# A change to a kernel

A Trainium2 kernel in raw Bass. Each change is traced through the code before it is run; then its result is given, and at the end why.

## The inputs

The reference program's inputs, by name, type and shape:

~~~text
L0_attn_x: float32 [4, 512, 256]
L0_attn_Wq: float32 [256, 512]
L0_attn_Wk: float32 [256, 128]
L0_attn_Wv: float32 [256, 128]
L0_attn_Wo: float32 [512, 256]
L0_attn_lambda_q1: float32 [16]
L0_attn_lambda_k1: float32 [16]
L0_attn_lambda_q2: float32 [16]
L0_attn_lambda_k2: float32 [16]
L0_attn_gn_w: float32 [512]
L0_attn_gn_b: float32 [512]
L0_ffn_router_w: float32 [8, 256]
L0_ffn_w_gate_up: float32 [8, 256, 1024]
L0_ffn_w_down: float32 [8, 512, 256]
L0_ffn_shared_gate_up: float32 [256, 1024]
L0_ffn_shared_down: float32 [512, 256]
~~~

## The kernel

This version passes the check below. Parts that the changes do not touch are left out, as marked.

~~~python
from contextlib import ExitStack
import numpy as np
import concourse.bass as bass
from concourse import mybir
F32 = mybir.dt.float32
BF16 = mybir.dt.bfloat16
I32 = mybir.dt.int32
ALU = mybir.AluOpType
ACT = mybir.ActivationFunctionType
AX = mybir.AxisListType
P = 128
B, T, D = 4, 512, 256
H, KV, DH = 16, 4, 16
HS = 2 * H
DV = 2 * DH
QT = T // P
DC = D // P
SLOTS = 6
QPART = (0, 0, 0, 1, 1, 2)
KPART = (0, 1, 2, 0, 1, 0)
KROWS = SLOTS * DH
MROWS = KROWS + 2
LAMBDA_INIT = 0.2
EPS = 1e-5
NEG = -1e30
BEGUN = 1
NP = 4
E, F = 8, 512
NTOK = B * QT
NROUTE = NTOK + E - 1
LOOPED = (NROUTE - 2) // 2
WUP = DC * 2 * F
WEXP = WUP + F // P * D
class Chain:
    def __init__(self, eng, sem):
        self.eng, self.sem, self.n = eng, sem, 0
    def link(self, ins):
        self.n += 1
        ins.then_inc(self.sem, 1)
        self.eng.wait_ge(self.sem, self.n)
STEPS = [(qt, g, kt) for qt in range(QT) for g in range(KV) for kt in range(qt + 1)]
NSTEP = len(STEPS)
NUNIT = QT * KV
DIAG = [n for n, (qt, g, kt) in enumerate(STEPS) if kt == qt]
def banks(qt):
    per = max(1, QT // (qt + 1))
    return [list(range(i, i + per)) for i in range(0, HS, per)]
NBANK = [len(banks(qt)) for qt in range(QT)]
FIRST_ST = [min(n for n, s in enumerate(STEPS) if s[0] == qt) for qt in range(QT)]
LAST_ST = [max(n for n, s in enumerate(STEPS) if s[0] == qt) for qt in range(QT)]
def spread(count, lo, hi):
    at = {}
    for i in range(count):
        at.setdefault(lo + i * (hi - lo) // count, []).append(i)
    return at
def bank_table(first):
    at = {}
    here = [(2, 0, 8), (3, 8, 19)] if first else [(3, 3, 19)]
    for back, rows in ((0, here), (-1, [(0, 19, 22), (1, 22, 28), (2, 28, 40)])):
        for qt, lo, hi in rows:
            for n, idx in spread(NBANK[qt], lo, hi).items():
                at.setdefault(n, []).extend((qt, i, back) for i in idx)
    return at
BANKS_FIRST, BANKS_LATER = bank_table(True), bank_table(False)
def banks_at(b, n):
    return [x for x in (BANKS_LATER if b else BANKS_FIRST).get(n, []) if x[2] == 0 or b < B - 1]
TASKS = {n: [] for n in range(NSTEP)}
# ... lines 68 to 75 left out
PER_TILE = ("turn", "project", "x2", "retake", "logits")
SHARED = [(name, fc) for fc in range(F // P) for name in ("shared_gate", "shared_up")] + [("shared_down", t) for t in range(QT)]
# ... lines 78 to 82 left out
TASKS[3].extend([("sum_squares", 2, 1), ("sum_squares", 3, 1)])
TASKS[4].append(("var", 0, 1))
TASKS[36].append(("residual", 0, 0))
TASKS[20].append(("bias", 0, 0))
for _qt in range(QT):
    for _i, _name in enumerate(PER_TILE):
        TASKS[6 + 5 * _qt + _i].append((_name, _qt, 1))
TASKS[27].append(("top", 0, 1))
TASKS[27].append(("gate", 0, 1))
for _i, (_name, _arg) in enumerate(SHARED):
    TASKS[28 + _i].append((_name, _arg, 1))
HEAD = [("v", 0, 0), ("prep", 0, 0), ("prep", 1, 0), ("banks", (0, 0, 8), 0), ("mt", 0, 0)]
for _k in range(6):
    HEAD += [("banks", (1, 16 * _k // 6, 16 * (_k + 1) // 6), 0), ("prep", 2 + _k, 0)]
HEAD.append(("mt", 1, 0))
BOUNDARY = [("v", 0, 0), ("norm", NUNIT - 1, 1), ("sum", QT - 1, 1)]
TAIL = [(_name, _arg, 1 if _name.startswith("late") else 0) for _name, _arg in (
    ("norm", NUNIT - 1), ("sum", QT - 1), ("late_gate", 0), ("late_up", 0), ("mean", 0), ("late_gate", 1), ("late_up", 1), ("square", 0),
    ("tail_turn", 0), ("tail_turn", 1), ("tail_turn", 2), ("sum_squares", 0), ("sum_squares", 1), ("sum_squares", 2), ("sum_squares", 3),
    ("late_gate", 2), ("late_up", 2), ("var", 0), ("tail_turn", 3), ("late_gate", 3), ("late_up", 3),
    ("tail_project", 0), ("late_down", 0), ("tail_project", 1), ("x2", 0), ("retake", 0), ("late_down", 1), ("tail_project", 2), ("x2", 1),
    ("logits", 0), ("retake", 1), ("late_down", 2), ("tail_project", 3), ("x2", 2), ("logits", 1), ("retake", 2), ("late_down", 3),
    ("x2", 3), ("logits", 2), ("retake", 3), ("logits", 3), ("top", 0), ("gate", 0))]
MISC_TASKS = ("v", "mt", "norm", "mean", "var", "turn", "project", "tail_project", "retake", "logits",
              "shared_gate", "shared_up", "shared_down", "bias")
ONCE = (("bias", 0), ("mt", 2))
def tasks_at(n, ahead, post):
    return [t for t in TASKS[n] if (t[2] == 0 and not (t[:2] in ONCE and post)) or (t[2] < 0 and ahead)
            or (t[2] > 0 and post and (ahead or t[:2] not in SHARED))]
def body_tasks(ahead, post):
    return [t for n in range(NSTEP) for t in tasks_at(n, ahead, post)]
NEAR_TASKS = ("v", "mt", "norm")
def is_near(name):
    return name in NEAR_TASKS
def near_count(tasks):
    return sum(is_near(t[0]) for t in tasks)
FIRST, TURN = HEAD + body_tasks(True, False), BOUNDARY + body_tasks(True, True)
NEAR_HEAD, NEAR_TURN = near_count(FIRST), near_count(TURN)
RING = 3
ST_HEAD, ST_PREP = 8, 8
ST_TURN = ST_PREP + 2 * NSTEP
def turned_maxima(b, qt, back):
    tasks, before = (FIRST, 0) if b == 0 else (TURN, NEAR_HEAD + (b - 1) * NEAR_TURN)
    return before + near_count(tasks[:tasks.index(("mt", qt, back)) + 1])
PREP = [("cos", 0), ("sin", 0), ("even", 0), ("odd", 0), ("cos", 1), ("sin", 1), ("rest", 0), ("even", 1), ("odd", 1),
        ("cos", 2), ("low", 0), ("sin", 2), ("rest", 1), ("even", 2), ("odd", 2), ("low", 1), ("rest", 2), ("low", 2)]
PREP_AT = {k: i for i, k in enumerate(PREP)}
PREP_DONE = {k: i + 1 for i, k in enumerate(PREP)}
NPREP = len(PREP)
HIGH_WRITES, REST_WRITES, START_REST = 3, 3, 5
PREP_FIRST = [-4, -4, -3, -3, -2, -1, -1, 0, 1, 2, 3, 4, 4, 5, 5, 6, 7, 8]
PREP_LATER = [0, 1, 2, 3, 4, 4, 5, 5, 6, 7, 8, 8, 9, 9, 10, 11, 12, 13]
def prep_step(b, what, pair):
    return (PREP_LATER if b else PREP_FIRST)[PREP_AT[(what, pair)]]
HALF = QT // 2
START = [(what, pair, 0) for what, pair in (
    ("cos", 0), ("sin", 0), ("even", 0), ("odd", 0), ("cos", 1), ("sin", 1), ("even", 1), ("odd", 1), ("rest", 0),
    ("cos", 2), ("sin", 2), ("even", 2), ("odd", 2), ("rest", 1), ("low", 0), ("rest", 2), ("low", 1))]
START += [("cos", 0, 1), ("sin", 0, 1), ("low", 2, 0)]
START += [(what, pair, 1) for what, pair in (
    ("even", 0), ("odd", 0), ("cos", 1), ("sin", 1), ("even", 1), ("odd", 1), ("rest", 0),
    ("cos", 2), ("sin", 2), ("even", 2), ("odd", 2), ("rest", 1), ("low", 0), ("rest", 2), ("low", 1), ("low", 2))]
START_DONE = {op: i + 1 for i, op in enumerate(START)}
START_CASTS = [(part, pair, half) for half in range(2) for part, pair in ((0, 0), (0, 1), (1, 0), (0, 2), (1, 1), (1, 2))]
def start_cast(part, pair, half):
    return [c for c in START_CASTS if c[0] == part].index((part, pair, half)) + 1
def build(nc, x, wqk, wv, wo, lams, gnw, gnb, cos_d, sin_d, ident_d, mask_d,
          router, w_up, w_down, s_up, s_down, counts_d, tokens_d, spare_d, out):
    q_parts = nc.dram_tensor("q_parts", (B, 3, QT, 2, DH // 2, 16, 2, P), BF16, kind="Internal").ap()
    k_parts = nc.dram_tensor("k_parts", (B, 3, 2, DH // 2, 16, QT, P), BF16, kind="Internal").ap()
    mrows = nc.dram_tensor("max_rows", (B, QT, 2 * HS, P), BF16, kind="Internal").ap()
    gated_rows = nc.dram_tensor("gated_rows", (B, T, D), F32, kind="Internal").ap()
    sorted_rows = nc.dram_tensor("sorted_rows", (NROUTE * P, D), F32, kind="Internal").ap()
    token_rows = nc.dram_tensor("token_rows", ((NTOK + NROUTE) * P, D), F32, kind="Internal").ap()
    slot_tokens = nc.dram_tensor("slot_tokens", (NROUTE * P, 1), I32, kind="Internal").ap()
    ctx = ExitStack()
    with ctx:
        def sb(name, shape, dt=F32):
            return ctx.enter_context(nc.sbuf_tensor(name, shape, dt))
        def sem(name):
            return ctx.enter_context(nc.semaphore(name))
        w_exp = sb("w_exp", [P, E * WEXP])
        work = sb("work", [P, 11264])
        class Place:
            def __init__(self, tensor):
                self.tensor, self.at = tensor, 0
            def take(self, columns, dt=F32):
                a = self.tensor[:, self.at:self.at + columns]
                self.at += columns
                return a if dt == F32 else a.bitcast(dt)
        early = Place(w_exp)
        raw = early.take(3 * 2 * T).rearrange("p (a h t) -> p a h t", a=3, h=2)
        q_mine = early.take(2 * 3 * T, BF16).rearrange("p (h s q a t) -> p h s q a t", h=2, s=3, q=QT, a=2)
        k_mine = early.take(3 * T, BF16).rearrange("p (s h q t) -> p s h q t", h=2, s=3, q=QT)
        q_stack = early.take(QT * HS * P // 2, BF16).rearrange("p (q r t) -> p q r t", q=QT, r=HS)
        k_stack = early.take(2 * QT * KV * P, BF16).rearrange("p (u r q t) -> p u r q t", u=2, q=QT, r=2 * KV)
        probs = early.take(NP * 2 * T).rearrange("p (n s t) -> p n s t", n=NP, s=2)
        zT = early.take(4 * P).rearrange("p (c t) -> p c t", c=4)
        assert early.at <= E * WEXP and 2 * WEXP <= 3 * 2 * T + 3 * 3 * T
        mine = Place(work)
        att = mine.take(QT * H * DV).rearrange("p (q h d) -> p q h d", q=QT, h=H)
        dev = mine.take(QT * H * DV).rearrange("p (q h d) -> p q h d", q=QT, h=H)
        sq = mine.take(QT * H * DV).rearrange("p (q h d) -> p q h d", q=QT, h=H)
# ... lines 186 to 235 left out
        before = sb("before", [P, P], BF16)
# ... lines 237 to 281 left out
        s_ps = ctx.enter_context(nc.psum_tensor("s_ps", [P, 2, T], F32))
        wide_ps = ctx.enter_context(nc.psum_tensor("wide_ps", [P, 4, T], F32))
        st_ps, far = wide_ps[:, 0:RING], wide_ps[:, RING]
        up_ps = wide_ps[:].rearrange("p (u h) t -> p u h t", u=2)
        pv_ps = ctx.enter_context(nc.psum_tensor("pv_ps", [P, T], F32))
        misc = ctx.enter_context(nc.psum_tensor("misc", [P, T], F32))
# ... lines 288 to 390 left out
        NCONST = 10
        def raw_q(pair, qs):
            return raw[:, pair].rearrange("p h (q t) -> p h q t", q=QT)[:, :, qs]
        def part_of(pair, s, qs):
            return k_mine[:, s, :, qs] if pair == 2 else q_mine[:, :, s, qs, pair]
        def prepare(eng, what, pair, rotated, qs):
            ts = slice(qs.start * P, qs.stop * P)
            X = raw[:, pair, :, ts]
# ... lines 399 to 410 left out
        ALL = slice(0, QT)
        HALVES = (slice(0, HALF), slice(HALF, QT))
        def st_at(b, n, s):
            return ST_HEAD + b * ST_TURN + (ST_PREP if b < B - 1 else 0) + 2 * n + s + 1
        def st_bank(v):
            return st_ps[:, (v - 1) % RING]
        def prep_slot(b, k):
            return k + 1 if b is None else ST_HEAD + b * ST_TURN + k + 1
        class Count:
            def __init__(self):
                self.n = 0
            def next(self):
                self.n += 1
                return self.n
        def store_q(engine, nb, first, end, qs, written):
            for h in range(2):
                if qs == ALL:
                    engine.dma_start(q_parts[nb, first:end, :, h].rearrange("s q j r a t -> (j r) (s q) (a t)"),
                                     q_mine[:, h, first:end].rearrange("p s q a t -> p (s q) (a t)")).then_inc(written, 16)
                    continue
                for s in range(first, end):
                    engine.dma_start(q_parts[nb, s, qs, h].rearrange("q j r a t -> (j r) q (a t)"),
                                     q_mine[:, h, s, qs].rearrange("p q a t -> p q (a t)")).then_inc(written, 16)
        def store_k(engine, nb, first, end, qs, written):
            engine.dma_start(k_parts[nb, first:end, :, :, :, qs].rearrange("s h j r q t -> (j r) (s h) (q t)"),
                             k_mine[:, first:end, :, qs].rearrange("p s h q t -> p (s h) (q t)")).then_inc(written, 16)
        @block.sync
        def _(sp):
            def load_x(b):
                sp.dma_start(xin[:], x[b].rearrange("(n p) d -> p n d", p=P)).then_inc(x_loaded, 16)
# ... lines 441 to 453 left out
            def load_rest():
                sp.dma_start(wo_sb[:], wo.rearrange("(c p) m -> p c m", p=P)).then_inc(wo_loaded, 16)
                sp.dma_start(w_sh[:, 0:WUP].rearrange("p (c n) -> p c n", c=DC), s_up.rearrange("(c p) n -> p c n", p=P)).then_inc(shared_loaded, 16)
                sp.dma_start(w_sh[:, WUP:WEXP].rearrange("p (c n) -> p c n", c=F // P), s_down.rearrange("(c p) n -> p c n", p=P)).then_inc(shared_loaded, 16)
                sp.dma_start(tokens[:], tokens_d).then_inc(tokens_ready, 16)
                sp.dma_start(slot_tokens, spare_d).then_inc(tokens_ready, 16)
                sp.wait_ge(zero_ready, 1)
                sp.dma_start(sorted_rows.rearrange("(n p) d -> p n d", p=P), zero_row.unsqueeze(1).to_broadcast([P, NROUTE, D])).then_inc(zeroed, 16)
            def load_q(b, qt, parts=(0, 1, 2)):
                for s in range(SLOTS):
                    if QPART[s] in parts:
                        sp.dma_start(q_stack[s * DH:(s + 1) * DH, qt],
                                     q_parts[b, QPART[s], qt].rearrange("h j r a t -> (h j) (r a t)")).then_inc(q_loaded[qt], 16)
            def load_k(b, parts, qs, loaded):
                for s in range(SLOTS):
                    if KPART[s] in parts:
                        sp.dma_start(k_stack[s * DH:(s + 1) * DH, b % 2, :, qs],
                                     k_parts[b, KPART[s], :, :, 0:2 * KV, qs].rearrange("h j r q t -> (h j) r (q t)")).then_inc(loaded, 16)
            def max_rows(b, qt, fills):
                sp.wait_ge(near_done, fills)
                sp.dma_start(mrows[b, qt], mT[:, qt % 2, :]).then_inc(max_stored, 16)
                sp.wait_ge(max_stored, (b * QT + qt + 1) * 16)
                sp.dma_start(q_stack[KROWS:MROWS, qt, :, :],
                             mrows[b, qt].rearrange("(m r) t -> m r t", m=2)).then_inc(max_loaded[qt], 16)
            def load_residual(b):
                if b > 0:
                    sp.wait_ge(x2_done, b * QT)
                sp.dma_start(xres[:], x[b].rearrange("(n p) d -> p n d", p=P)).then_inc(xres_loaded, 16)
            def load_experts(first, end):
                for e in range(first, end):
                    w = w_exp[:, e * WEXP:(e + 1) * WEXP]
                    sp.dma_start(w[:, 0:WUP].rearrange("p (c n) -> p c n", c=DC), w_up[e].rearrange("(c p) n -> p c n", p=P)).then_inc(experts_loaded, 16)
                    sp.dma_start(w[:, WUP:WEXP].rearrange("p (c n) -> p c n", c=F // P), w_down[e].rearrange("(c p) n -> p c n", p=P)).then_inc(experts_loaded, 16)
            def store_gated(b):
                sp.wait_ge(gated_done, b + 1)
                sp.dma_start(gated_rows[b].rearrange("(n p) d -> p n d", p=P), gated_out[:]).then_inc(gated_stored, 16)
            def move_parts(b):
# ... lines 491 to 495 left out
                if nb > 1:
                    sp.wait_ge(st_full, st_at(nb - 2, NSTEP - 1, 1))
                sp.wait_ge(high_written, nb * HIGH_WRITES * 16)
                load_k(nb, (0,), ALL, k_loaded)
# ... lines 500 to 510 left out
                load_q(nb, 1, (1, 2))
            def body(b, prep, post):
                if post:
                    sp.wait_ge(st_full, st_at(b - 1, NSTEP - 1, 1))
                    load_q(b, 3)
                if not post:
                    max_rows(b, 2, turned_maxima(b, 2, 0))
                if prep:
                    move_parts(b)
                    if b + 2 < B:
                        sp.wait_ge(prep_done, (b + 1) * NPREP)
                        load_x(b + 2)
                else:
                    load_experts(0, 2)
                max_rows(b, 3, turned_maxima(b, 3, 0))
                if prep:
                    sp.wait_ge(st_full, st_at(b, LAST_ST[2], 1))
                    load_q(b + 1, 2)
                    max_rows(b + 1, 0, turned_maxima(b, 0, -1))
                if post:
                    store_gated(b - 1)
                if prep:
                    max_rows(b + 1, 1, turned_maxima(b, 1, -1))
                else:
                    sp.wait_ge(st_full, st_at(b, LAST_ST[1], 1))
                    load_experts(2, 3)
                    sp.wait_ge(st_full, st_at(b, LAST_ST[2], 1))
                    load_experts(3, 4)
                load_residual(b)
                if prep:
                    max_rows(b + 1, 2, turned_maxima(b, 2, -1))
# ... lines 542 to 570 left out
            body(B - 1, False, True)
            sp.wait_ge(pv_step, B * NSTEP)
            load_experts(4, E)
            sp.wait_ge(gated_stored, (BEGUN + B - 1) * 16)
# ... lines 575 to 579 left out
            def load_tile(i, pair, r):
                if not (isinstance(pair, int) and pair == 0):
                    sp.wait_ge(turned, i - 1)
                sp.dma_start(xe[:, r], sorted_rows[bass.ds(i * P, P), :]).then_inc(tile_loaded[r], 16)
            def routed_turn(k, r):
                load_tile(2 * k + r, k, r)
# ... lines 586 to 606 left out
        def _(pe):
            near, other = Count(), Count()
            bank = Count()
            def prep(b, k):
# ... lines 611 to 627 left out
                last.then_inc(st_full, 1)
            def score_bank(b, qt, i):
                v = bank.next()
                if v > 2:
                    pe.wait_ge(bank_done, v - 2)
                rows = banks(qt)[i]
                w = (qt + 1) * P
                keys = k_stack[:, b % 2]
                for n, hs in enumerate(rows):
                    gs = hs // 4
                    o = s_ps[:, (v - 1) % 2, n * w:(n + 1) * w]
                    nc.tensor.matmul(o, q_stack[0:KROWS, qt, hs, :], keys[0:KROWS, gs, 0:qt + 1, :], start=True, stop=False)
                    last = nc.tensor.matmul(o[:, w - P:w], identb[:], mask[:], start=False, stop=True)
                last.then_inc(bank_full, 1)
            def await_stacks(b, qt):
                pe.wait_ge(q_loaded[qt], (b + 1) * SLOTS * 16)
                if qt == 0:
                    pe.wait_ge(ones_ready, 1)
                if qt == 0 and b == 0:
                    pe.wait_ge(near_loaded, SLOTS * 16)
                if qt == (2 if b == 0 else 0):
                    pe.wait_ge(k_loaded, (b + 1) * SLOTS * 16)
            def task(name, arg, b):
                if name == "banks":
                    qt, lo, hi = arg
                    if lo == 0:
                        await_stacks(b, qt)
                    for i in range(lo, hi):
                        score_bank(b, qt, i)
                if name == "prep":
                    prep(b, arg)
# ... lines 659 to 734 left out
                elif name == "retake":
                    pe.wait_ge(x2_done, b * QT + arg + 1)
                    for ch in range(DC):
                        last = nc.tensor.transpose(here[:, ch * P:(ch + 1) * P], x2[:, b * QT + arg, ch * P:(ch + 1) * P], ident[:])
                elif name == "logits":
                    for ch in range(DC):
                        last = nc.tensor.matmul(here[:, 0:E], x2T[:, ch, arg * P:(arg + 1) * P], router_sb[:, ch, :],
                                                start=(ch == 0), stop=(ch == DC - 1))
                elif name in ("shared_gate", "shared_up"):
                    at = (F if name == "shared_up" else 0) + arg * P
                    for ch in range(DC):
                        last = nc.tensor.matmul(here[:], w_sh[:, ch * 2 * F + at:ch * 2 * F + at + P], x2T[:, ch, :],
                                                start=(ch == 0), stop=(ch == DC - 1))
                elif name == "shared_down":
                    for fc in range(F // P):
                        last = nc.tensor.matmul(here[:, 0:D], shared_hidT[:, fc, arg * P:(arg + 1) * P], w_sh[:, WUP + fc * D:WUP + (fc + 1) * D],
                                                start=(fc == 0), stop=(fc == F // P - 1))
                last.then_inc(near_full if is_near(name) else far_full, 1)
            def scores(b, n, s):
                qt, g, kt = STEPS[n]
                v = st_at(b, n, s)
                if s == 0 and n == FIRST_ST[qt]:
                    pe.wait_ge(max_loaded[qt], (b + 1) * 16)
                pe.wait_ge(st_done, v - RING)
                gs = 2 * g + s
                nc.tensor.matmul(st_bank(v), k_stack[0:MROWS, b % 2, gs, kt, :],
                                 q_stack[0:MROWS, qt, gs * 4:gs * 4 + 4, :], start=True, stop=True).then_inc(st_full, 1)
            def weigh(b, n):
                qt, g, kt = STEPS[n]
                u = qt * KV + g
                if kt == qt:
                    pe.wait_ge(diag_done, b * NUNIT + DIAG.index(n) + 1)
                else:
                    pe.wait_ge(st_done, st_at(b, n, 1))
                if kt == 0:
                    if b * NUNIT + u > 0:
                        pe.wait_ge(pv_done, b * NUNIT + u)
                for s in range(2):
                    last = nc.tensor.matmul(pv_ps[s * 64:(s + 1) * 64, :], vo[:, kt, g, :], probs[:, n % NP, s, :],
                                            start=(kt == 0), stop=(kt == qt))
                last.then_inc(pv_step, 1)
            def body(b, prep_next, post):
                if prep_next and b > 0:
                    for k in range(ST_PREP):
                        prep(b, k)
                for s in range(2):
                    scores(b, 0, s)
                scores(b, 1, 0)
                for n in range(NSTEP):
                    if n + 1 < NSTEP:
                        scores(b, n + 1, 1)
                    now = banks_at(b, n)
                    for part in (0, 1):
                        if part == 1 and n > 0:
                            weigh(b, n - 1)
                        if part == 1 and n + 2 < NSTEP:
                            scores(b, n + 2, 0)
                        for qt, i, back in (now[:(len(now) + 1) // 2], now[(len(now) + 1) // 2:])[part]:
                            if i == 0:
                                await_stacks(b - back, qt)
                            score_bank(b - back, qt, i)
                    for name, arg, back in tasks_at(n, prep_next, post):
                        task(name, arg, b - back)
                weigh(b, NSTEP - 1)
            def boundary(b):
                for name, arg, back in BOUNDARY:
                    task(name, arg, b - back)
            pe.wait_ge(ident_loaded, 16)
            for k in range(ST_PREP):
                prep(None, k)
            pe.wait_ge(consts_loaded, NCONST * 16)
            pe.wait_ge(consts_ready, 2)
            for name, arg, _ in HEAD:
                task(name, arg, 0)
            body(0, True, False)
            for b in range(1, B - 1):
                boundary(b)
                body(b, True, True)
            boundary(B - 1)
            body(B - 1, False, True)
            for name, arg, back in TAIL:
                task(name, arg, B - 1 - back)
            pe.wait_ge(near_done, near.n)
            pe.wait_ge(far_done, other.n)
            pe.wait_ge(chosen_done, 1)
            nc.tensor.matmul(misc[:, 0:NTOK * E], before[:], chosenb[:], start=True, stop=True)
            nc.tensor.matmul(misc[:, NTOK * E:2 * NTOK * E], onesb[:], chosenb[:], start=True, stop=True).then_inc(ranked, 1)
            for fc in range(F // P):
                for half, done in ((0, tail_silu), (1, tail_hid)):
                    if fc > 0:
                        pe.wait_ge(done, fc)
                    for ch in range(DC):
                        at = ch * 2 * F + half * F + fc * P
                        last = nc.tensor.matmul(s_ps[:, half], w_sh[:, at:at + P], x2T[:, ch, :], start=(ch == 0), stop=(ch == DC - 1))
                    last.then_inc(tail_full, 1)
            pe.wait_ge(tail_silu, F // P)
            pe.wait_ge(tail_hid, F // P)
            for t in range(QT):
                if t >= 2:
                    pe.wait_ge(tail_added, t - 1)
                for fc in range(F // P):
                    last = nc.tensor.matmul(s_ps[:, t % 2, 0:D], shared_hidT[:, fc, t * P:(t + 1) * P],
                                            w_sh[:, WUP + fc * D:WUP + (fc + 1) * D], start=(fc == 0), stop=(fc == F // P - 1))
                last.then_inc(tail_full, 1)
            pe.wait_ge(tail_added, QT)
            def turn_tile(pair, r):
                i = 2 * pair + r
                pe.wait_ge(tile_loaded[r], (pair + 1) * 16)
                if not (isinstance(i, int) and i == 0):
                    pe.wait_ge(turned_done, i)
                for ch in range(DC):
                    last = nc.tensor.transpose(s_ps[:, 0, ch * P:(ch + 1) * P], xe[:, r, ch * P:(ch + 1) * P], ident[:])
                last.then_inc(turned, 1)
            def up(pair, r, e):
                i = 2 * pair + r
                pe.wait_ge(turned_done, i + 1)
                if not (isinstance(i, int) and i < 2):
                    pe.wait_ge(hid_done, BEGUN + i - 1)
                for half in range(2):
                    for ch in range(DC):
                        w = w_exp[:, bass.ds(e * WEXP + ch * 2 * F + half * F, F)]
                        last = nc.tensor.matmul(up_ps[:, r, half, :], xeT[:, r, ch, :], w, start=(ch == 0), stop=(ch == DC - 1))
                last.then_inc(up_full, 1)
            def turn_hidden(pair, r):
                i = 2 * pair + r
                pe.wait_ge(hid_done, BEGUN + i + 1)
                if not (isinstance(i, int) and i == 0):
                    pe.wait_ge(hidT_done, BEGUN + i)
                for ch in range(F // P):
                    last = nc.tensor.transpose(s_ps[:, 1, ch * P:(ch + 1) * P], hid[:, r, ch * P:(ch + 1) * P], ident[:])
                last.then_inc(hid_turned, 1)
            def down(pair, r, e):
                i = 2 * pair + r
                pe.wait_ge(hidT_done, BEGUN + i + 1)
                if not (isinstance(i, int) and i < 1):
                    pe.wait_ge(down_done, BEGUN + i)
                for fc in range(F // P):
                    w = w_exp[:, bass.ds(e * WEXP + WUP + fc * D, D)]
                    last = nc.tensor.matmul(pv_ps[:, 0:D], hidT[:, r, fc, :], w, start=(fc == 0), stop=(fc == F // P - 1))
                last.then_inc(down_full, 1)
            def owner_of(i):
                return pe.value_load(owner[0:1, bass.ds(i, 1)], min_val=0, max_val=E - 1)
            pe.wait_ge(owners_done, 1)
            pe.wait_ge(experts_loaded, 2 * E * 16)
            turn_tile(0, 0)
            up(0, 0, owner_of(0))
            turn_tile(0, 1)
            def routed_turn(k, r):
                i = 2 * k + r
                static = isinstance(i, int)
                turn_hidden(k, r)
                if not (static and i + 1 >= NROUTE):
                    up(k + r, 1 - r, owner_of(i + 1))
                if not (static and i + 2 >= NROUTE):
                    turn_tile(k + 1, r)
                down(k, r, owner_of(i))
            with pe.Fori(0, LOOPED) as k:
                for r in range(2):
                    routed_turn(k, r)
            for i in range(2 * LOOPED, NROUTE):
                routed_turn(i // 2, i % 2)
        @block.scalar
        def _(act):
            near, other = Count(), Count()
            def evacuate(b, k):
                v = prep_slot(b, k)
                act.wait_ge(st_full, v)
                if b == 0 and k >= DC and k % 2 == 0:
                    act.wait_ge(start_dve, START_DONE[("low", (k - DC) // 2, 1)])
                nc.scalar.copy(xT[:, k] if k < DC else raw[:, (k - DC) // 2, (k - DC) % 2], st_bank(v)).then_inc(st_done, 1)
            def cast(nb, part, pair):
                if part == 0:
                    if pair == 0:
                        if nb == 1:
                            for half in range(2):
                                act.wait_ge(start_high_written[half], HIGH_WRITES * 16)
                                act.wait_ge(start_rest_written[half], START_REST * 16)
                        else:
                            act.wait_ge(high_written, (nb - 1) * HIGH_WRITES * 16)
                            act.wait_ge(rest_written, (nb - 1) * REST_WRITES * 16)
                    act.wait_ge(prep_done, (nb - 1) * NPREP + PREP_DONE[("odd", pair)])
                    nc.scalar.copy(part_of(pair, 0, ALL), raw_q(pair, ALL)).then_inc(high_done, 1)
                else:
                    act.wait_ge(prep_done, (nb - 1) * NPREP + PREP_DONE[("rest", pair)])
                    nc.scalar.copy(part_of(pair, 1, ALL), raw_q(pair, ALL)).then_inc(mid_done, 1)
            def casts_at(b, n):
                found = []
                for pair in range(3):
                    for part, what in ((0, "odd"), (1, "rest")):
                        if max(prep_step(b, what, pair) + 2, 0) == n:
                            found.append((PREP_AT[(what, pair)], part, pair))
                return [x[1:] for x in sorted(found)]
            def task(name, arg, b):
                if name == "square":
                    act.wait_ge(centred, b + 1)
                    if not (isinstance(b, int) and b == 0):
                        act.wait_ge(gated_stored, (BEGUN + b) * 16)
                    for qt in range(QT):
                        nc.scalar.activation(sq[:, qt], dev[:, qt], ACT.Square).then_inc(squared, 1)
                if name == "var":
                    act.wait_ge(scale_ready, b + 1)
                    for r in range(4):
                        ins = nc.scalar.activation(wo_now[:, r], wo_sb[:, r], ACT.Copy, scale=head_scale[:, r:r + 1])
                    ins.then_inc(wo_scaled, 1)
                if name == "late_gate":
                    act.wait_ge(late_full, 2 * arg + 1)
                    if arg >= 2:
                        act.wait_ge(late_hid, arg - 1)
                    nc.scalar.activation(late_silus[:, arg % 2], s_ps[:, 0], ACT.Silu).then_inc(late_silu, 1)
                if name == "tail_turn":
                    act.wait_ge(tail_turned, arg + 1)
                    nc.scalar.copy(tail_zT[:, arg], st_ps[:, arg % RING].rearrange("p (r t) -> p r t", r=4)).then_inc(tail_taken, 1)
                if name == "top":
                    act.wait_ge(top_found, b + 1)
                    nc.scalar.activation(gate[:, 0], top_now[:], ACT.Exp, scale=-1.0).then_inc(gate_exp, 1)
                if name == "prep":
                    evacuate(b, arg)
                if name not in MISC_TASKS:
                    return
                v = (near if is_near(name) else other).next()
                if name == "bias":
                    act.wait_ge(far_full, v)
                    nc.scalar.copy(gb_wo[:], far[:, 0:D]).then_inc(far_done, 1)
                    act.wait_ge(far_done, v)
                    act.sem_inc(bias_ready, 1)
                if name == "shared_gate":
                    if arg == 0:
                        act.wait_ge(gated_done, b + 1)
                    act.wait_ge(far_full, v)
                    nc.scalar.activation(shared_silu, far, ACT.Tanh, scale=0.5).then_inc(shared_tanh, 1)
                if name == "v":
                    act.wait_ge(near_full, v)
                    nc.scalar.copy(vo[:, :, :, 0:DV], misc[:].rearrange("p (t g d) -> p t g d", t=QT, g=KV)).then_inc(near_done, 1)
                elif name == "turn":
                    act.wait_ge(far_full, v)
                    nc.scalar.copy(zT[:], far.rearrange("p (r t) -> p r t", r=4)).then_inc(far_done, 1)
                elif name == "retake":
                    act.wait_ge(far_full, v)
                    nc.scalar.copy(x2T[:, :, arg * P:(arg + 1) * P], far[:, 0:D].rearrange("p (c t) -> p c t", c=DC)).then_inc(far_done, 1)
            def body(b, prep, post):
                if prep and b > 0:
                    for k in range(ST_PREP):
                        evacuate(b, k)
                for n in range(NSTEP):
                    qt, g, kt = STEPS[n]
                    for s in range(2):
                        v = st_at(b, n, s)
                        act.wait_ge(st_full, v)
                        if s == 0 and b * NSTEP + n >= NP:
                            act.wait_ge(pv_step, b * NSTEP + n + 1 - NP)
                        nc.scalar.activation(probs[:, n % NP, s], st_bank(v), ACT.Exp, scale=float(DH) ** -0.5).then_inc(st_done, 1)
                    if n >= 2:
                        finish_unit(b, n - 2)
                    for name, arg, back in tasks_at(n - 1, prep, post) if n else []:
                        task(name, arg, b - back)
                    for part, pair in casts_at(b, n) if prep else []:
                        cast(b + 1, part, pair)
                for name, arg, back in tasks_at(NSTEP - 1, prep, post):
                    task(name, arg, b - back)
                finish_unit(b, NSTEP - 1)
            def finish_unit(b, n):
                qt, g, kt = STEPS[n]
                if kt != qt:
                    return
                u = qt * KV + g
                act.wait_ge(pv_step, b * NSTEP + n + 1)
                nc.scalar.copy(ol[:, u % 2], pv_ps[:]).then_inc(pv_done, 1)
            for k in range(ST_PREP):
                evacuate(None, k)
            act.wait_ge(lam_summed, 1)
            nc.scalar.activation(lame[:], lams2[:], ACT.Exp).then_inc(lam_exp, 1)
            for part, pair, half in START_CASTS:
                act.wait_ge(start_dve, START_DONE[(("odd", "rest")[part], pair, half)])
                nc.scalar.copy(part_of(pair, part, HALVES[half]), raw_q(pair, HALVES[half])).then_inc((start_high, start_mid)[part], 1)
            qs = HALVES[1]
            act.wait_ge(start_high, start_cast(0, 1, 1))
# ... lines 1011 to 1017 left out
            for name, arg, _ in HEAD:
                task(name, arg, 0)
            def boundary(b):
                for name, arg, back in BOUNDARY:
                    task(name, arg, b - back)
            body(0, True, False)
            for b in range(1, B - 1):
# ... lines 1025 to 1028 left out
            for name, arg, back in TAIL:
                task(name, arg, B - 1 - back)
            for fc in range(F // P):
                act.wait_ge(tail_full, 2 * fc + 1)
# ... lines 1033 to 1035 left out
            def take_tile(pair, r):
                act.wait_ge(turned, 2 * pair + r + 1)
                nc.scalar.copy(xeT[:, r], s_ps[:, 0, 0:D].rearrange("p (c t) -> p c t", c=DC)).then_inc(turned_done, 1)
            def make_silu(pair, r):
                act.wait_ge(up_full, 2 * pair + r + 1)
                nc.scalar.activation(silu[:, r], up_ps[:, r, 0, :], ACT.Silu).then_inc(silu_done, 1)
            def take_hidden(pair, r):
                act.wait_ge(hid_turned, 2 * pair + r + 1)
                nc.scalar.copy(hidT[:, r], s_ps[:, 1].rearrange("p (c t) -> p c t", c=F // P)).then_inc(hidT_done, 1)
# ... lines 1045 to 1047 left out
            def routed_turn(k, r):
                i = 2 * k + r
                static = isinstance(i, int)
                take_hidden(k, r)
                if not (static and i + 1 >= NROUTE):
                    make_silu(k + r, 1 - r)
                if not (static and i + 2 >= NROUTE):
                    take_tile(k + 1, r)
            with act.Fori(0, LOOPED) as k:
# ... lines 1057 to 1066 left out
        def _(pool):
            c = Chain(pool, pool_chain)
            def prep(b, op):
# ... lines 1070 to 1084 left out
                ins.then_inc(prep_done, 1)
            def task(name, arg, b):
                if name == "residual":
                    pool.wait_ge(bias_ready, 1)
                    pool.wait_ge(xres_loaded, (b + 1) * 16)
                    nc.gpsimd.tensor_tensor(xres[:], xres[:], gb_wo[:].unsqueeze(1).to_broadcast([P, QT, D]), ALU.add).then_inc(xres_ready, 1)
                elif name == "var":
                    pool.wait_ge(att_var, b + 1)
                    c.link(nc.gpsimd.tensor_tensor(head_scale[:], head_var[:], halfneg[:].to_broadcast([P, 4]), ALU.pow))
                    nc.gpsimd.tensor_tensor(head_scale[:], head_scale[:], gw[:], ALU.mult).then_inc(scale_ready, 1)
                elif name in ("project", "tail_project"):
                    pool.wait_ge(y_var, b * QT + arg + 1)
                    nc.gpsimd.tensor_tensor(rstd[:, arg % 2:arg % 2 + 1], mv[:, arg % 2, 1:2], halfneg[:], ALU.pow).then_inc(y_rstd, 1)
            def body(b, prep_next, post):
                for what, pair in PREP if prep_next else []:
                    if prep_step(b, what, pair) < 0:
                        prep(b + 1, (what, pair))
                for n in range(NSTEP):
                    qt, g, kt = STEPS[n]
                    if kt == qt:
                        pool.wait_ge(st_done, st_at(b, n, 1))
                        pool.sem_inc(exps_taken, 1)
                        e = probs[:, n % NP].rearrange("p s (r q) -> p (s r) q", r=4)
                        nc.gpsimd.affine_select(out=e, in_=e, compare_op=ALU.is_ge, fill=0.0, base=0,
                                                pattern=[[0, 8], [1, P]], channel_multiplier=-1).then_inc(diag_done, 1)
                    if n >= 1:
                        for name, arg, back in tasks_at(n - 1, prep_next, post):
                            task(name, arg, b - back)
                    if prep_next:
                        for what, pair in PREP:
                            if prep_step(b, what, pair) == n:
                                prep(b + 1, (what, pair))
                for name, arg, back in tasks_at(NSTEP - 1, prep_next, post):
                    task(name, arg, b - back)
            c.link(nc.gpsimd.memset(halfneg[:], -0.5))
            nc.gpsimd.memset(k_stack[KROWS:P], 1.0).then_inc(ones_ready, 1)
# ... lines 1121 to 1128 left out
            for name, arg, back in TAIL:
                task(name, arg, B - 1 - back)
            pool.wait_ge(zeroed, 16)
            pool.wait_ge(slots_done, 1)
# ... lines 1133 to 1146 left out
            def final_rstd_of(g):
                pool.wait_ge(final_var, g + 1)
                nc.gpsimd.tensor_tensor(rstdf[:, g * 4:(g + 1) * 4], mvf[:, g * 4:(g + 1) * 4, 1], halfneg[:].to_broadcast([P, 4]),
                                        ALU.pow).then_inc(final_rstd, 1)
# ... lines 1151 to 1161 left out
        def _(dve):
# ... lines 1163 to 1165 left out
            def maximum(qt, i):
                v = bank.next()
                rows = banks(qt)[i]
                dve.wait_ge(bank_full, v)
                w = (qt + 1) * P
                nc.vector.tensor_reduce(out=mneg[:, qt, rows[0]:rows[-1] + 1],
                                        in_=s_ps[:, (v - 1) % 2, 0:len(rows) * w].rearrange("p (r k) -> p r k", r=len(rows)),
                                        axis=AX.X, op=ALU.max, negate=True).then_inc(bank_done, 1)
                if i == NBANK[qt] - 1:
                    dve.wait_ge(bank_done, v)
                    c.link(nc.vector.tensor_copy(msplit[:, qt % 2, 0:HS], mneg[:, qt]))
                    nc.vector.tensor_tensor(msplit[:, qt % 2, HS:2 * HS], mneg[:, qt], msplit[:, qt % 2, 0:HS],
                                            ALU.subtract).then_inc(split_done, 1)
            def task(name, arg, b, ahead=False):
                if name == "banks":
                    for i in range(arg[1], arg[2]):
# ... lines 1182 to 1184 left out
                if name == "mt":
                    dve.wait_ge(near_full, v)
                    if not (isinstance(b, int) and b == 0 and arg < 2):
                        dve.wait_ge(max_stored, (b * QT + arg - 1) * 16)
                    nc.vector.tensor_copy(mT[:, arg % 2, :], misc[0:2 * HS, 0:P // 2].bitcast(BF16)).then_inc(near_done, 1)
# ... lines 1190 to 1220 left out
                elif name == "var":
                    dve.wait_ge(far_full, v)
                    nc.vector.tensor_scalar(head_var[:], far[:, 0:4], EPS, None, ALU.add).then_inc(far_done, 1)
                    dve.wait_ge(far_done, v)
                    dve.sem_inc(att_var, 1)
                elif name in ("project", "tail_project"):
                    dve.wait_ge(far_full, v)
                    if arg == 0:
                        dve.wait_ge(xres_ready, b + 1)
                    nc.vector.tensor_tensor(y[:, arg % 2], far[:, 0:D], xres[:, arg], ALU.add).then_inc(far_done, 1)
                    dve.wait_ge(far_done, v)
                    c.link(nc.vector.bn_stats(st6[:], y[:, arg % 2]))
                    dve.sem_inc(stats_taken, 1)
                    c.link(nc.vector.bn_aggr(mv[:, arg % 2], st6[:]))
                    nc.vector.tensor_scalar(mv[:, arg % 2, 1:2], mv[:, arg % 2, 1:2], EPS, None, ALU.add).then_inc(y_var, 1)
                elif name == "x2":
                    dve.wait_ge(y_rstd, b * QT + arg + 1)
                    nc.vector.tensor_scalar(x2[:, b * QT + arg], y[:, arg % 2], mv[:, arg % 2, 0:1],
                                            rstd[:, arg % 2:arg % 2 + 1], ALU.subtract, ALU.mult).then_inc(x2_done, 1)
                elif name == "logits":
                    dve.wait_ge(far_full, v)
                    nc.vector.tensor_copy(logits[:, b * QT + arg], far[:, 0:E]).then_inc(far_done, 1)
                elif name == "late_up":
                    dve.wait_ge(late_full, 2 * arg + 2)
                    dve.wait_ge(late_silu, arg + 1)
                    nc.vector.tensor_tensor(late_hidT[:, arg], late_silus[:, arg % 2], s_ps[:, 1], ALU.mult).then_inc(late_hid, 1)
                elif name == "late_down":
                    dve.wait_ge(late_full, 2 * (F // P) + arg + 1)
                    rows = x2[:, b * QT + arg]
                    nc.vector.tensor_tensor(rows, rows, s_ps[:, arg % 2, 0:D], ALU.add).then_inc(late_added, 1)
                elif name == "shared_gate":
                    dve.wait_ge(shared_tanh, b * (F // P) + arg + 1)
                    nc.vector.scalar_tensor_tensor(shared_silu, shared_silu, 1.0, far, ALU.add, ALU.mult).then_inc(far_done, 1)
                elif name == "shared_up":
                    dve.wait_ge(far_full, v)
                    nc.vector.scalar_tensor_tensor(shared_hidT[:, arg], shared_silu, 0.5, far, ALU.mult, ALU.mult).then_inc(far_done, 1)
                elif name == "shared_down":
                    dve.wait_ge(far_full, v)
                    rows = x2[:, b * QT + arg]
                    nc.vector.tensor_tensor(rows, rows, far[:, 0:D], ALU.add).then_inc(far_done, 1)
                elif name == "top":
                    dve.wait_ge(far_done, other.n)
                    nc.vector.tensor_reduce(out=top_now[:], in_=logits[:, b * QT:(b + 1) * QT], axis=AX.X, op=ALU.max).then_inc(top_found, 1)
                elif name == "gate":
                    dve.wait_ge(gate_exp, b + 1)
                    c.link(nc.vector.tensor_scalar(gate[:, 0], gate[:, 0], 1.0, None, ALU.add))
                    c.link(nc.vector.reciprocal(gate[:, 1], gate[:, 0]))
                    nc.vector.tensor_tensor(gated_out[:], x2[:, b * QT:(b + 1) * QT], gate[:, 1].unsqueeze(2).to_broadcast([P, QT, D]),
                                            ALU.mult).then_inc(gated_done, 1)
            def body(b, ahead, post):
                for n in range(NSTEP):
                    for qt, i, back in banks_at(b, n):
                        maximum(qt, i)
                    for name, arg, back in tasks_at(n, ahead, post):
                        task(name, arg, b - back, ahead)
            def boundary(b):
                for name, arg, back in BOUNDARY:
                    task(name, arg, b - back)
            for begun in (hid_done, hidT_done, down_done):
                dve.sem_inc(begun, BEGUN)
            dve.sem_inc(gated_stored, BEGUN * 16)
            nc.vector.memset(zero_row, 0.0).then_inc(zero_ready, 1)
            c.link(nc.vector.memset(onesb[:], 1.0))
            c.link(nc.vector.memset(msplit[:, :, 2 * HS:P], 0.0))
            c.link(nc.vector.memset(averager[:], 1.0 / (T * DV)))
            c.link(nc.vector.memset(vo[:, :, :, DV:2 * DV], 1.0))
            dve.wait_ge(consts_loaded, NCONST * 16)
            nc.vector.tensor_copy(identb[:], ident[:]).then_inc(consts_ready, 1)
            nc.vector.tensor_copy(mask[:], mask_f[:]).then_inc(consts_ready, 1)
            c.link(nc.vector.tensor_scalar(before[:], mask_f[:], 0.0, None, ALU.is_lt))
            c.link(nc.vector.tensor_tensor(lamp[:], lamv[:, 0:4:2, :], lamv[:, 1:4:2, :], ALU.mult))
            nc.vector.tensor_reduce(out=lams2[:], in_=lamp[:], axis=AX.X, op=ALU.add).then_inc(lam_summed, 1)
            rotated = [att[:].rearrange("p q h d -> p (q h d)").rearrange("p (a h t) -> p a h t", a=2, h=2)[:, i] for i in range(2)]
            dve.wait_ge(rope_loaded, 32)
            for what, pair, half in START:
                if what == "cos":
                    dve.wait_ge(st_done, prep_slot(None, 2 * pair + 3))
                    if pair > 0:
                        dve.wait_ge(start_dve, START_DONE[("odd", pair - 1, half)])
                elif what == "even":
                    dve.wait_ge(start_dve, START_DONE[("sin", pair, half)])
                elif what == "rest":
                    dve.wait_ge(start_high, start_cast(0, pair, half))
                elif what == "low":
                    dve.wait_ge(start_mid, start_cast(1, pair, half))
                prepare(nc.vector, what, pair, rotated, HALVES[half]).then_inc(start_dve, 1)
            dve.wait_ge(lam_exp, 1)
            c.link(nc.vector.tensor_tensor(neglam[:], lame[:, 1:2], lame[:, 0:1], ALU.subtract))
            nc.vector.tensor_scalar(neglam[:], neglam[:], -LAMBDA_INIT, None, ALU.add).then_inc(lam_ready, 1)
            for name, arg, _ in HEAD:
                task(name, arg, 0)
            body(0, True, False)
            dve.wait_ge(zeroed, 16)
            for b in range(1, B - 1):
                boundary(b)
                body(b, True, True)
            boundary(B - 1)
            body(B - 1, False, True)
            for name, arg, back in TAIL:
                task(name, arg, B - 1 - back)
            dve.wait_ge(near_done, near.n)
            dve.wait_ge(far_done, other.n)
            dve.wait_ge(x2_done, NTOK)
            tok = [P, NTOK, E]
            expert = counts[:, 0:E].unsqueeze(1).to_broadcast(tok)
            c.link(nc.vector.tensor_reduce(out=top[:], in_=logits[:], axis=AX.X, op=ALU.max))
            c.link(nc.vector.tensor_tensor(is_top[:], logits[:], top[:].unsqueeze(2).to_broadcast(tok), ALU.is_equal))
            c.link(nc.vector.tensor_scalar(is_top[:], is_top[:], -float(E), float(E), ALU.mult, ALU.add))
# ... lines 1329 to 1373 left out
            def make_hidden(pair, r):
                i = 2 * pair + r
                dve.wait_ge(silu_done, i + 1)
                nc.vector.tensor_tensor(hid[:, r], silu[:, r], up_ps[:, r, 1, :], ALU.mult).then_inc(hid_done, 1)
            def take_routed(pair, r):
                i = 2 * pair + r
                dve.wait_ge(down_full, i + 1)
                if not (isinstance(pair, int) and pair == 0):
                    dve.wait_ge(routed_stored[r], pair * 16)
                nc.vector.tensor_copy(yo[:, r], pv_ps[:, 0:D]).then_inc(down_done, 1)
            def routed_turn(k, r):
                i = 2 * k + r
                if not (isinstance(i, int) and i + 1 >= NROUTE):
                    make_hidden(k + r, 1 - r)
                take_routed(k, r)
# ... lines 1389 to 1396 left out
            def final_shift(g):
                dve.wait_ge(final_rstd, g + 1)
                rows = slice(g * 4, (g + 1) * 4)
                c.link(nc.vector.tensor_scalar(shift[:, rows], mvf[:, rows, 0], -1.0, None, ALU.mult))
                nc.vector.tensor_tensor(shift[:, rows], shift[:, rows], rstdf[:, rows], ALU.mult).then_inc(final_shifted, 1)
# ... lines 1402 to 1420 left out
def kernel(**inputs):
# ... lines 1422 to 1444 left out
    t = {n: nc.dram_tensor(n + "_in", v.shape, mybir.dt.from_np(v.dtype), kind="ExternalInput").ap() for n, v in arrays.items()}
    out = nc.dram_tensor("out", (B, T, D), F32, kind="ExternalOutput").ap()
# ... lines 1447 to 1452 left out
~~~

## The check

Each version is built for the chip and then run in the instruction-level simulator with its race detector on. The run must end, and the outputs must be finite and agree with the reference within bounds. A version can fail by a data race, a semaphore race, a deadlock, NaN or inf, wrong values, a read of memory that it has not written, or a refusal by the build. The simulator fills memory that was never written with NaN and refuses most reads of bytes that still belong to an earlier tile.

## Change 1, to the kernel above

~~~diff
--- before.py
+++ after.py
@@ -131,7 +131,7 @@
 NPREP = len(PREP)
 HIGH_WRITES, REST_WRITES, START_REST = 3, 3, 5
 PREP_FIRST = [-4, -4, -3, -3, -2, -1, -1, 0, 1, 2, 3, 4, 4, 5, 5, 6, 7, 8]
-PREP_LATER = [0, 1, 2, 3, 4, 4, 5, 5, 6, 7, 8, 8, 9, 9, 10, 11, 12, 13]
+PREP_LATER = [0, 0, 1, 1, 2, 3, 3, 4, 4, 5, 6, 6, 7, 8, 8, 9, 10, 11]
 def prep_step(b, what, pair):
     return (PREP_LATER if b else PREP_FIRST)[PREP_AT[(what, pair)]]
 HALF = QT // 2
@@ -921,7 +921,7 @@
                 found = []
                 for pair in range(3):
                     for part, what in ((0, "odd"), (1, "rest")):
-                        if max(prep_step(b, what, pair) + 2, 0) == n:
+                        if max(prep_step(b, what, pair) + 1, 0) == n:
                             found.append((PREP_AT[(what, pair)], part, pair))
                 return [x[1:] for x in sorted(found)]
             def task(name, arg, b):
@@ -1269,10 +1269,10 @@
                                             ALU.mult).then_inc(gated_done, 1)
             def body(b, ahead, post):
                 for n in range(NSTEP):
+                    for name, arg, back in tasks_at(n, ahead, post):
+                        task(name, arg, b - back, ahead)
                     for qt, i, back in banks_at(b, n):
                         maximum(qt, i)
-                    for name, arg, back in tasks_at(n, ahead, post):
-                        task(name, arg, b - back, ahead)
             def boundary(b):
                 for name, arg, back in BOUNDARY:
                     task(name, arg, b - back)
~~~

### Trace

1. The hunks, in order:
   - `PREP_LATER`: the steps at which Pool runs rope preparation for the next batch in bodies b ≥ 1 move earlier (last 13 → 11). Touches `raw`, `q_mine`, `k_mine`, `prep_done`.
   - `casts_at`: the ScalarE cast follows its preparation by 1 step instead of 2, also for b = 0. Touches `high_done`, `mid_done`, `prep_done`.
   - VectorE `body`: in each step the tasks now precede the `maximum` calls. Touches `bank_full`, `bank_done`, `far_full`, `near_full`, the two `s_ps` score banks, `far`.

2. `PREP_LATER` by hand: odd0 1, rest0 3, low0 6; odd1 4, rest1 7, low1 9; odd2 8, rest2 10, low2 11. The list has 18 non-decreasing entries, matching `NPREP`, so Pool's order stays that of `PREP`, and `PREP_DONE` counts still hold. The bodies of `prep` and `prepare` are partly left out.

3. Casts for b ≥ 1: odd0 at 2, rest0 at 4, odd1 at 5, rest1 at 8, odd2 at 9, rest2 at 11. Can Pool and ScalarE now block each other? At step 11 ScalarE waits `prep_done` for rest2, which Pool issues in step 10. Pool's low2 in step 11 comes after the cast's source is ready, and ScalarE's step 11 exps need only `pv_step` for step 7. No cycle shows.

4. Casts for b = 0 with `PREP_FIRST`: odd0 (-3) and rest0 (-1) both land at step 0 through `max(..., 0)`, sorted odd0 first. If Pool's rest0 waits on the odd0 cast, ScalarE reaches it after the step 0 exps, and those wait only on `st_full`. rest2 at 7 is cast at 8. Each cast keeps `act.wait_ge(prep_done, ...)`, so the data stay ordered.

5. VectorE order: PE in step n issues every `score_bank` of the step before `for name, arg, back in tasks_at(...)`. Its rule is `if v > 2: pe.wait_ge(bank_done, v - 2)`. VectorE raises `bank_done` only in `maximum`, now after the step's tasks. Question: can a step hold three or more banks plus a VectorE task that waits for PE's task of the same step?

6. Bank counts: `banks` gives NBANK = 8, 16, 32, 32. `BANKS_LATER` row (3, 3, 19) puts 32 banks over 16 steps, two each. Take b = 1, step 4, `var`: PE's two banks need the two of step 3, and VectorE finished those in step 3. PE then reaches its task, so the two banks of that step are safe. Step 17 (`project`, 2) closes likewise.

7. Row (0, 19, 22): `19 + i*3//8` puts i = 0, 1, 2 at step 19, i = 3, 4, 5 at 20 and 6, 7 at 21. It applies for back = -1 when b < B - 1, so at b = 1. Bank numbers: `HEAD` makes 24, body 0 makes 32 + 32 + 8 + 16 + 32 = 120, total 144. In body 1 qt 3 takes 145–176, step 19 takes 177–179 and step 20 takes 180–182.

8. Among the tasks at step 20, b = 1: `6 + 5*2 + 4 = 20` gives ("logits", 2, 1), and post is true. Bias is dropped through `ONCE`. Among others, step 19 carries retake, evacuated by ScalarE.

9. Step 20 run: suppose VectorE has finished through 179. It meets logits' `dve.wait_ge(far_full, v)` before any `maximum`. PE issues 180 and 181 in part 0, then in part 1 bank 182 needs `bank_done >= 180`. Maximum 180 sits behind VectorE's logits wait. PE's logits matmul, which would raise `far_full`, sits behind bank 182. Each engine waits for the other; ScalarE and Pool raise neither semaphore.

10. Does the printed code offer a way out? `far_full` is incremented by PE's `task` alone, in task order, and `v` numbers this very task as ScalarE's counter does (VectorE's counter line is left out). `bank_done` comes from `maximum` alone. The old order had VectorE free 180 first. The cycle closes on every schedule.

11. An earlier stop is possible: body 0 has 4 banks per step in steps 0–7 and 3 at step 8, and `mt` 2 lies in left-out lines. Wherever it sits beside three or more banks, VectorE's `near_full` wait would lock in the same way. Step 22 at b = 1 (`project` 3 with three banks) has the same shape.

12. Weighing: the preparation and cast moves keep their waits. The reordered VectorE body forms a certain cycle no later than b = 1, step 20, before any output is compared. A hang is expected.

Verdict before the run: it deadlocks (chance of passing: 3 in 100).

### Result

The version deadlocked.

~~~text
DeadlockException: Deadlock detected!
simulate(): machine quiescent with 18 timeline(s) still parked — deadlock:
  Core 0: DVE waits for PE, PE waits for DVE.
  The program has branches, so an instruction said to be still to come may never run.
  Core 0: DVE is stuck at I-6675 (Reciprocal, kernel.py:1194): near_full (Sem133) is 3 and must be >= 4. PE I-733 (Matmult, kernel.py:708) would add 1, but comes 8 instructions a
~~~

## Trying a fix

Step 11 of the trace describes the shape: VectorE waits for `near_full` 4 while it is 3, ahead of its step's maxima. The stuck `Reciprocal` at left-out line 1194 is likely a `norm` rather than `mt`. All but two maxima, and any closing one, must precede the tasks.

~~~diff
--- before.py
+++ after.py
@@ -1270,7 +1270,11 @@
             def body(b, ahead, post):
                 for n in range(NSTEP):
+                    now = banks_at(b, n)
+                    cut = max([0, len(now) - 2] + [k + 1 for k, (qt, i, back) in enumerate(now) if i == NBANK[qt] - 1])
+                    for qt, i, back in now[:cut]:
+                        maximum(qt, i)
                     for name, arg, back in tasks_at(n, ahead, post):
                         task(name, arg, b - back, ahead)
-                    for qt, i, back in banks_at(b, n):
+                    for qt, i, back in now[cut:]:
                         maximum(qt, i)
             def boundary(b):
~~~

At most two maxima stay behind the tasks, so every `bank_done` wait of `score_bank` in that step is met before PE reaches its tasks. A maximum that closes a query tile still precedes them, so `split_done` and the reuse of `msplit` keep their old order. The earlier preparation and casts keep their printed waits. The remaining risk is a wait or buffer reuse in the left-out lines of `prep`, which the deadlock may have hidden. Chance of passing: 82 in 100.

The patched version passed the check.

The pass confirms that this order lets the run end, and it cures the fault: in steps with more than two banks or with a closing one, one or more maxima precede the tasks again, which gives up part of the reordering there. "any closing one, must precede the tasks" was not tested: it guesses at PE's left-out `mt` lines. `norm` is likewise a guess. The patched version was not run on a chip. Changing PE's bank order instead is another place to mend.

## Why change 1 failed

The rule comes from `score_bank`, which waits `bank_done` for `v - 2`: in a step of more than two banks, VectorE must raise `bank_done` for all but the last two before it waits on a PE task of that step. The maxima-first order protected this. VectorE's queue is strict FIFO by the Trainium skill, which also gives unsatisfiable waits as a cause of hangs, so a chip would hang too (not run).

The trace in hindsight. Steps 5 and 9 decided it. The banks 180 to 182 at b = 1, step 20, recount correctly, but the run stopped sooner, at an instance that step 11 foresaw in kind; it named `mt` 2, where the Reciprocal likely points to `norm`. `HEAD` holds three near tasks (`v`, `mt` 0 and `mt` 1), so `near_full` 4 belongs to body 0. The message as printed ends before it names PE's own wait. Step 3 is false in "need only `pv_step` for step 7": those exps also have `act.wait_ge(st_full, v)`. Steps 2, 10 and 11 touched left-out lines. In the patched version maximum 180 comes before the logits wait, and step 22 of b = 1 likewise runs its first maximum ahead of `project`. That version keeps the earlier preparation and casts, so its pass supports the conclusions of steps 2 to 4 under the simulator.

To carry over. When one engine's work within a step is reordered, check whether the other engine needs more releases in that step than earlier steps have already given, here more than two score banks, before it issues what the moved wait needs.
